# A change to a kernel

A Trainium2 kernel in raw Bass for eight cores. Each change is traced through the code before it is run; then its result is given, and at the end why.

## The inputs

From the reference program:

~~~python
kernel_name = 'mk_xattn_seq_d2_seqx_r4_b6f3cc'
~~~

The reference program's inputs, by name, type and shape, before any split over the cores:

~~~text
x: float32 [8, 512, 256]
ctx_1024: float32 [8, 1601, 256]
mask_SxS_fc0: float32 [512, 512]
L0_xattn_wq: float32 [256, 256]
L0_xattn_wk: float32 [256, 256]
L0_xattn_wv: float32 [256, 256]
L0_xattn_wo: float32 [256, 256]
L0_xattn_bo: float32 [256]
L0_xattn_gq: float32 [256]
L0_xattn_gkv: float32 [256]
L1_xattn_attn_ln_w: float32 [256]
L1_xattn_attn_ln_b: float32 [256]
L1_xattn_q_w: float32 [256, 256]
L1_xattn_q_b: float32 [256]
L1_xattn_k_w: float32 [256, 256]
L1_xattn_v_w: float32 [256, 256]
L1_xattn_v_b: float32 [256]
L1_xattn_o_w: float32 [256, 256]
L1_xattn_o_b: float32 [256]
L1_xattn_cross_ln_w: float32 [256]
L1_xattn_cross_ln_b: float32 [256]
L1_xattn_cq_w: float32 [256, 256]
L1_xattn_cq_b: float32 [256]
L1_xattn_ck_w: float32 [256, 256]
L1_xattn_cv_w: float32 [256, 256]
L1_xattn_cv_b: float32 [256]
L1_xattn_co_w: float32 [256, 256]
L1_xattn_co_b: float32 [256]
L1_xattn_mlp_ln_w: float32 [256]
L1_xattn_mlp_ln_b: float32 [256]
L1_xattn_fc1_w: float32 [1024, 256]
L1_xattn_fc1_b: float32 [1024]
L1_xattn_fc2_w: float32 [256, 1024]
L1_xattn_fc2_b: float32 [256]
~~~

## The kernel

This version passes the check below. Parts that the changes do not touch are left out, as marked.

~~~python
from contextlib import ExitStack
import concourse.bass as bass
import concourse.mybir as mybir
CORES = 8
P = 128
S, D = 512, 256
H, DH = 16, 16
KV = 1601
F = 1024
NHALF = 2
HQ = S // NHALF
HT = HQ // P
GH = 8
NG = H // GH
GW = GH * DH
VH = DH + 1
DC = D // P
FC = F // P
NQT = S // P
KVT = -(-KV // P)
SCALE = DH ** -0.5
EPS_RMS, EPS_LN = 1e-6, 1e-5
NPAR = 2
PW = P // NPAR
PB = GH // 2 // NPAR
# ... lines 26 to 37 left out
NPART = 3
PR = DH * len(K_PARTS)
PH = 4
NPASS = GH // PH
# ... lines 42 to 51 left out
NSLOT = 4
DVE_MASKED, POOL_MASKED = (2,), (0, 3)
ROW_NAMES = ["L0_xattn_gq", "L0_xattn_bo", "L1_xattn_v_b", "L1_xattn_o_b",
# ... lines 55 to 58 left out
PLAIN_COLS = [n for n in COL_NAMES if n != "L1_xattn_fc1_b"]
BOUND_OF = ["L0_xattn_wk", "L0_xattn_wq", "L1_xattn_ck_w", "L1_xattn_cq_w"]
# ... lines 61 to 73 left out
    def __init__(self, sem, unit=1):
        self.sem, self.unit, self.value = sem, unit, 0
# ... lines 76 to 80 left out
        self.bank, self.reader, self.full, self.read, self.before = bank, reader, full, read, before
class Ring:
    def __init__(self, first, full, read):
        self.first, self.full, self.read = first, full, read
        self.count, self.last = 0, [None] * len(full)
# ... lines 86 to 88 left out
        one = Use(self.first + i, reader, self.full[i].next(), self.read[reader][i].next(), self.last[i])
        self.last[i] = one.read
# ... lines 91 to 93 left out
        self.name, self.index, self.keys, self.masked = name, index, keys, masked
# ... lines 95 to 97 left out
        self.chunks = [(c * width, min(width, keys - c * width)) for c in range(self.NCH)]
        self.rows = [min(P, keys - t * P) for t in range(self.KT)]
        self.steps = -(-self.KT // ST)
L0, SELF, CROSS = Stage("L0", 0, KV, False), Stage("self", 1, S, True), Stage("cross", 2, KV, False)
STAGES = (L0, SELF, CROSS)
class MaxItem:
    def __init__(self, of, qt, j, chunk):
        self.of, self.qt, self.j, self.chunk = of, qt, j, chunk
        row = j * HT + qt if of.st.masked else (j % NPAR * PB + j // NPAR) * HT + qt
        self.col = row * of.st.NCH + chunk
# ... lines 108 to 110 left out
        self.st, self.half, self.first = STAGES[n // (NHALF * NG)], n // NG % NHALF, n % NG == 0
# ... lines 112 to 114 left out
        self.slot = n % NSLOT
UNITS = [Unit(n) for n in range(len(STAGES) * NHALF * NG)]
# ... lines 117 to 123 left out
        self.maxima = [MaxItem(self, qt, j, c) for qt, c, j in order]
# ... lines 125 to 128 left out
PASSES = [Pass(n) for n in range(len(UNITS) * NPASS)]
class Job:
    def __init__(self, kind, st=None, half=None, **more):
        self.kind, self.st, self.half, self.more = kind, st, half, more
        self.split = kind in ("key", "query0", "q", "k")
        self.two = kind in ("key", "query0") or kind == "q" and st is SELF
        self.reader = "dve" if kind in ("sums", "out", "max", "fc1_early", "fc2", "key", "query0", "bound", "total") else "act"
    def __getattr__(self, name):
        return self.more[name]
class Slot:
    def __init__(self, step=None, fills=(), smalls=()):
# ... lines 140 to 150 stand in the diff
        slots.append(Slot(None, fills, smalls))
        return slots[-1]
    def steps(some):
        for one in some:
            for i in range(one.st.steps):
                at[one.n, i] = Slot((one, i))
                slots.append(at[one.n, i])
    def near(u, k):
        n = UNITS[u].st.steps
        return at[u * NPASS + k // n, k % n]
    def maxima(one, some):
        some = [x if isinstance(x, tuple) else (x, 1) for x in some]
        total, n, done, taken = sum(x for _, x in some), len(one.maxima), 0, 0
        for slot, weight in some:
            done += weight
            upto = n * done // total
# ... lines 167 to 205 stand in the diff
        at[n - 1, LEAD + 1].smalls.append(Job("max", of=PASSES[n]))
    maxima(PASSES[1], [(x, 4) for x in soon] + [(at[0, i], 5) for i in range(LEAD)])
    at[0, LEAD + 1].smalls.append(Job("max", of=PASSES[1]))
    for n in range(2, 8):
        lead(n)
    for u in (0, 1, 2):
        near(u + 1, 1).smalls.insert(0, Job("sums", unit=UNITS[u]))
    for t, kind in ((0, "oT"), (2, "out"), (4, "hT"), (6, "k"), (8, "q")):
        near(3, t).smalls.append(Job(kind, L0, 0))
    near(3, 10).loads += [("queries", 4), ("queries", 5)]
    for i, (o, chunk) in enumerate((o, chunk) for o in range(DC) for chunk in CROSS.chunks):
# ... lines 217 to 219 left out
    gap(cross_values[0], smalls=[Job("sums", unit=UNITS[3])]).loads.append(("self_ones",))
    gap(cross_values[1], smalls=[Job("oT", L0, 1)])
    gap(*cross_values[2:5], smalls=[Job("out", L0, 1)])
    gap(cross_values[5], smalls=[Job("hT", L0, 1)])
    gap(cross_values[6], smalls=[Job("k", L0, 1)])
    gap(cross_values[7], smalls=[Job("q", L0, 1)]).loads.append(("keys", SELF, 0, 0))
    gap(Job("v", L0, 0), Job("v", L0, 1)).loads.append(("keys", SELF, 1, 0))
    maxima(PASSES[8], [gap(cross_values[8]), gap(cross_values[9])])
    gap(cross_values[10], smalls=[Job("max", of=PASSES[8])])
# ... lines 229 to 247 left out
    near(7, 2).max_late = True
    gap(smalls=[Job("max", of=PASSES[16])])
    soon = [gap(), gap(), gap()]
    steps(PASSES[16:24])
    maxima(PASSES[17], [(x, 4) for x in soon] + [(at[16, i], 5) for i in range(LEAD)])
# ... lines 253 to 257 left out
    for t, job in ((1, Job("sums", unit=UNITS[7])), (2, Job("oT", SELF, 1)), (3, Job("out", SELF, 1)), (5, Job("hT", SELF, 1)),
                   (6, Job("q", SELF, 1))):
# ... lines 260 to 264 left out
    early = [Job("fc1_early", CROSS, 0, m=m) for m in range(0, FC, 2)]
    for i in (0, 1):
        near(11, 5 + i).smalls.append(early[i])
    gap(early[2]).gelu = 0
    gap(early[3], smalls=[Job("sums", unit=UNITS[11])])
    gap(smalls=[Job("oT", CROSS, 1)]).gelu = 1
    gap(smalls=[Job("out", CROSS, 1)])
# ... lines 272 to 277 left out
    for before, slot in zip(slots, slots[1:]):
        slot.prev = before.step
    return slots
def build(nc, a, out):
    ctx = ExitStack()
    with ctx:
        def sb(name, shape, dt=F32):
            return ctx.enter_context(nc.sbuf_tensor(name, shape, dt))
        def sem(name):
            return ctx.enter_context(nc.semaphore(name))
# ... lines 288 to 301 left out
        queries = sb("queries", [P, NSLOT, GH, HQ], BF16)
        queries_h = queries[:, :, :, :].bitcast(F16)[:, :, 0:GH // NPAR]
        values_ctx = sb("values_ctx", [P, NG, KVT, GH, VH])
        values_self = sb("values_self", [P, NG, NQT, GH, VH])
# ... lines 306 to 322 left out
        row = {n: rows[:, i] for i, n in enumerate(ROW_NAMES)}
        cols = sb("cols", [P, len(PLAIN_COLS), DC])
        col = {n: cols[:, i] for i, n in enumerate(PLAIN_COLS)}
        fc1_b = sb("fc1_b", [P, FC])
# ... lines 327 to 337 left out
        bound = sb("bound", [P, 2, 2 * DC])
# ... lines 339 to 341 left out
        total = sb("total", [P, 2])
# ... lines 343 to 345 left out
        NTT = KVT + NQT
# ... lines 347 to 349 left out
        spread = sb("spread", [P, 2, NTT])
        rstd = sb("rstd", [P, NTT])
# ... lines 352 to 363 left out
        c_tok = probs[:, :, :].rearrange("p n e -> p (n e)")[:, 0:KVT * D].rearrange("p (t d) -> p t d", t=KVT)
# ... lines 365 to 380 left out
        SC = {L0: 0, CROSS: 1}
# ... lines 382 to 384 left out
        def keys(st):
            return {L0: keys_l0, SELF: keys_self, CROSS: keys_cross}[st]
        def values(st):
# ... lines 388 to 394 left out
        slots = timeline()
# ... lines 396 to 416 left out
        for slot in slots:
# ... lines 418 to 478 left out
        for slot in slots:
# ... lines 480 to 488 left out
        w_late = sem("weights_loaded")
        masks_loaded, fc_loaded = sem("masks_loaded"), sem("fc_weights_loaded")
        raw_loaded = sem("raw_context_loaded")
        consts_set, ident_made, mean_set = sem("constants_set"), sem("ident_made"), sem("means_set")
        mask_step = sem("mask_split_step")
        bias_made, cross_biased = sem("query_bias_made"), sem("cross_bias_made")
        squared, vec_made, token_max_made = sem("weights_squared"), sem("bound_vectors_made"), sem("token_max_made")
# ... lines 496 to 500 left out
        self_ones, cross_ones = sem("ones_set_self"), sem("ones_set_cross")
        y_stored = sem("y_stored")
        max_step, max_first = signal("max_negated"), signal("max_first_part")
# ... lines 504 to 524 stand in the diff
        late += [("col", n) for n in PLAIN_COLS[2:]]
        n_late = len(late) + 1
        out_w = {L0: w["L0_xattn_wo"], SELF: w["L1_xattn_o_w"], CROSS: w["L1_xattn_co_w"]}
        out_b = {"L0": row["L0_xattn_bo"], "self": row["L1_xattn_o_b"], "cross": row["L1_xattn_co_b"],
                 "mlp": row["L1_xattn_fc2_b"]}
        ln_w = {L0: col["L1_xattn_attn_ln_w"], SELF: col["L1_xattn_cross_ln_w"], CROSS: col["L1_xattn_mlp_ln_w"]}
        ln_b = {L0: col["L1_xattn_attn_ln_b"], SELF: col["L1_xattn_cross_ln_b"], CROSS: col["L1_xattn_mlp_ln_b"]}
# ... lines 532 to 537 left out
        def cut(slot, i, n=4):
# ... lines 539 to 547 left out
        with nc.Block() as block:
            @block.sync
            def _(sp):
                def load_constant(kind, n, loaded):
                    if kind == "w":
                        sp.dma_start(w[n], a[n].rearrange("(c p) o -> p c o", p=P)).then_inc(loaded, 16)
                    if kind == "row":
                        sp.dma_start(row[n], a[n].rearrange("(a d) -> a d", a=1).broadcast_to([P, D])).then_inc(loaded, 16)
                    if kind == "col":
                        sp.dma_start(col[n], a[n + "_col"]).then_inc(loaded, 16)
                def load_piece(i):
                    ts = pieces[i]
                    if i in PX:
# ... lines 561 to 567 stand in the diff
                    k0, k1 = key_pieces[st, g][piece]
                    if st is SELF:
                        for i in range(NXP):
                            sp.wait_ge(*ring_last["x", i][0])
                        sources = [the("k", L0, h) for h in range(NHALF)]
                    else:
                        sources = [one for one in jobs["key", st, None] if one.o == g and k0 <= one.chunk[0] < k1]
                    if st is CROSS and g == 0:
                        sp.wait_ge(*the("total", CROSS).use.full)
                    if st is CROSS and g == NG - 1:
                        sp.wait_ge(*jobs["value", CROSS, None][-1].use.full)
                    for n, i in enumerate(some):
# ... lines 580 to 583 left out
                        src = k_dram[st.index][part, g * GW:(g + 1) * GW, k0:k1]
                        if st is SELF:
                            src = src.rearrange("(h d) t -> d h t", d=DH)
                            dst = keys_self[i * DH:(i + 1) * DH, g * GH:(g + 1) * GH, k0:k1]
                        else:
                            e, r = divmod(i, len(CK_PARTS))
                            src = src.rearrange("(b e d) t -> e d b t", d=DH, e=NPAR)[e]
                            row0 = e * PW + r * DH
                            dst = keys(st)[row0:row0 + DH, g * GH // NPAR:(g + 1) * GH // NPAR, k0:k1]
                        sp.dma_start(dst, src).then_inc(key_at[st, g, k0][0], 16)
                def set_ones(which):
                    if which == "self_ones":
                        for i in range(NXP):
                            sp.wait_ge(*ring_last["x", i][0])
                        src = ones_b[PR:PR + NPART, :].unsqueeze(1).broadcast_to([NPART, H, S])
                        sp.dma_start(keys_self[PR:PR + NPART, :, :], src).then_inc(self_ones, 16)
                    else:
                        sp.wait_ge(*jobs["value", CROSS, None][-1].use.full)
                        for e in range(NPAR):
                            sp.dma_start(cross_flat[e * PW + KP:e * PW + KM, :], l0_flat[e * PW + KP:e * PW + KM, :]).then_inc(cross_ones, 16)
                def load_queries(unit):
# ... lines 605 to 608 left out
                    if unit.st is SELF:
                        for i in Q_ORDER:
# ... lines 611 to 614 left out
                            src = q_dram[SELF.index][unit.half][:, part, unit.g, :].rearrange("(h d) t -> d h t", d=DH)
                            sp.dma_start(queries[i * DH:(i + 1) * DH, unit.slot], src).then_inc(q_loaded[unit.slot].sem, 16)
                        return
                    for r in CQ_ORDER:
# ... lines 619 to 622 left out
                        for e in range(NPAR):
                            src = q_dram[unit.st.index][unit.half][:, part, unit.g, :].rearrange("(b e d) t -> e d b t", d=DH, e=NPAR)[e]
                            row0 = e * PW + r * DH
                            sp.dma_start(queries_h[row0:row0 + DH, unit.slot], src).then_inc(q_loaded[unit.slot].sem, 16)
                def store_parts(job):
                    if job.alone:
                        for part, made in enumerate(job.made_at):
# ... lines 630 to 635 left out
                            src = job.parts[:, part].rearrange("p (o t) -> p o t", o=NG)
                            sp.dma_start(dst, src).then_inc(job.stored_at[part][0], 16)
# ... lines 638 to 647 left out
                def load_max_rows(job):
                    unit, part = job.of.unit, job.of.part
                    sp.wait_ge(*job.use.read)
                    if unit.st is not SELF:
                        n = 2 * PB * HT
                        for e in range(NPAR):
                            d = queries_h[e * PW + KP:e * PW + KM, unit.slot, part * PB:(part + 1) * PB, :]
                            dst = bass.AP(tensor=d.tensor, offset=d.offset, ap=[list(d.ap[0]), [P, PB * HT], [1, P]])
                            sp.dma_start(dst, neg_rows[e * n:(e + 1) * n, :]).then_inc(job.loaded_at[0], 16)
                        return
                    d = queries[PR:PR + NPART, unit.slot, part * PH:(part + 1) * PH, :]
# ... lines 659 to 678 stand in the diff
                        store_parts(job)
                    deferred = [job for job in slot.late() if job.split]
                    for job in slot.jobs():
# ... lines 682 to 686 left out
                            sp.dma_start(out[t0:t0 + P, :], x_cur[:, job.half, job.t]).then_inc(y_stored, 16)
                    for what, *which in slot.loads:
                        if what == "keys":
# ... lines 690 to 698 stand in the diff
                        sp.dma_start(mask_k, a["mask_T"].rearrange("(t p) q -> p t q", p=P)).then_inc(masks_loaded, 16)
                    if slot.step and slot.step[0] is PASSES[2] and slot.step[1] == 4:
                        for c in range(DC):
                            sp.dma_start(c_raw[:, c, :], a["ctx_T"][c * P:(c + 1) * P, :]).then_inc(raw_loaded, 16)
                    if slot.step and slot.step[0] is PASSES[(last_self.n + 1) * NPASS] and slot.step[1] == 1:
# ... lines 704 to 708 left out
            def _(pool):
                nc.gpsimd.memset(neg_half[:, :], -0.5).then_inc(consts_set, 1)
# ... lines 711 to 713 left out
                nc.gpsimd.memset(all_ones[:, :], 1.0).then_inc(consts_set, 1)
                nc.gpsimd.memset(one_col[:, :], 1.0).then_inc(consts_set, 1)
                pool.wait_ge(ident_made, 3)
                pool.wait_ge(consts_set, 3)
                nc.gpsimd.memset(c_one[0:2, :], MAX_UNIT).then_inc(key_ones, 1)
                pool.wait_ge(key_ones, 1)
                nc.gpsimd.memset(ones_b[PR:PR + NPART, :], 1.0).then_inc(key_ones, 1)
                pool.wait_ge(key_ones, 2)
                for m in (ident, ident_b, ident_h):
# ... lines 723 to 740 stand in the diff
                        square(n)
                    for i, n in enumerate(("L1_xattn_cross_ln_w", "L1_xattn_cross_ln_b")):
                        nc.gpsimd.tensor_tensor(bias_sq[:, i, :], col[n], col[n], ALU.mult).then_inc(vec_made, 1)
# ... lines 744 to 747 left out
                    nc.gpsimd.tensor_tensor(bias_sq[:, 0, :], col[n], col[n], ALU.mult).then_inc(vec_made, 1)
                def power(job):
                    s = SC[job.st]
                    pool.wait_ge(*job.bound_at)
                    if job.kind == "bound":
                        nc.gpsimd.tensor_tensor(key_scale[:, s, :], bound[:, s, 0:DC], neg_half[:, 0:DC], ALU.pow).then_inc(power_made.sem, 1)
                    else:
                        nc.gpsimd.tensor_tensor(query_up[:, s:s + 1], total[:, s:s + 1], neg_half[:, 0:1], ALU.pow).then_inc(power_made.sem, 1)
                def start_norm(i):
                    ts = pieces[i]
                    pool.wait_ge(*step_at[i][3])
                    nc.gpsimd.tensor_tensor(rstd[:, ts[0]:ts[-1] + 1], spread[:, 1, ts[0]:ts[-1] + 1],
                                            neg_half[:, ts[0]:ts[-1] + 1], ALU.pow).then_inc(rstd_made.sem, 1)
                def start_x(h):
                    pool.wait_ge(*hat_at[PX[h]])
                    if h == 0:
                        pool.wait_ge(first_loaded["row", "L0_xattn_gq"], 16)
                        pool.wait_ge(first_loaded["row", "L0_xattn_bo"], 16)
                    nc.gpsimd.tensor_tensor(x_cur[:, h], x_res[:, h], row["L0_xattn_gq"].unsqueeze(1).broadcast_to([P, HT, D]),
                                            ALU.mult).then_inc(xn_made, 1)
                    pool.wait_ge(xn_made, h + 1)
                    pool.wait_ge(*the("xturn", L0, h).use.full)
                    nc.gpsimd.tensor_tensor(x_res[:, h], x_cur[:, h], out_b["L0"].unsqueeze(1).broadcast_to([P, HT, D]),
                                            ALU.add).then_inc(res_made.sem, 1)
# ... lines 772 to 780 left out
                power(the("bound", L0))
                start_norm(2)
                power(the("total", L0))
                for i in range(3, len(pieces) - 1):
                    start_norm(i)
# ... lines 786 to 794 stand in the diff
                        add_mask(slot, c)
                    for job in slot.mids + slot.smalls:
                        if job.kind in ("bound", "total"):
# ... lines 798 to 804 left out
                    for job in slot.fills:
                        if job.kind == "query0" and job.half:
                            start_x(job.half)
                        if job.kind == "v":
                            pool.wait_ge(*job.use.read)
                            for t in range(HT):
                                dst = values_self[:, :, job.half * HT + t, :, 0:DH]
                                last = nc.gpsimd.tensor_tensor(dst, dst, by_head(row["L1_xattn_v_b"]), ALU.add)
                            last.then_inc(biased.sem, 1)
                        if job.kind == "value" and job.st is CROSS:
                            pool.wait_ge(*job.use.read)
                            for i, t in enumerate(job.ts):
                                r = CROSS.rows[t]
# ... lines 818 to 824 stand in the diff
                        pool.wait_ge(*jobs["value", L0, None][-1].use.full)
                        nc.gpsimd.tensor_scalar(mask_rest, mask_k, MASK_FLOOR, None, ALU.max).then_inc(mask_step, 1)
                        for k in range(NPART):
# ... lines 828 to 833 left out
            def _(dve):
# ... lines 835 to 837 left out
                def start_norm(i):
                    ts = pieces[i]
                    t0, t1 = ts[0], ts[-1] + 1
                    dve.wait_ge(piece_loaded[i], 16)
                    settle(dve, "dve")
                    for t in ts:
                        src, r = tile_src[t]
                        last = nc.vector.bn_stats(stats[0:r, t, :], src)
                    last.then_inc(norm_step.sem, 1)
                    dve.wait_ge(*step_at[i][0])
                    settle(dve, "dve")
                    for t in ts:
                        src, r = tile_src[t]
                        last = nc.vector.bn_aggr(mean_var[0:r, t, :], stats[0:r, t, :])
                    last.then_inc(norm_step.sem, 1)
                    dve.wait_ge(*step_at[i][1])
                    nc.vector.tensor_tensor(spread[:, 0, t0:t1], mean_var[:, t0:t1, 0], mean_var[:, t0:t1, 0], ALU.mult).then_inc(norm_step.sem, 1)
# ... lines 855 to 866 stand in the diff
                        f, p = job.proj[:, 0:cw], job.parts[:, :, 0:cw]
                        dve.wait_ge(*job.use.read)
                        nc.vector.tensor_tensor(f, f, p[:, 0, :], ALU.subtract).then_inc(rest_step.sem, 1)
# ... lines 870 to 879 left out
                    if job.kind == "key":
                        nc.vector.scalar_tensor_tensor(out=job.parts[:, 1, 0:cw], in0=b[:, 0:cw], scalar=key_scale[:, s, job.o:job.o + 1],
                                                       in1=job.parts[:, 0, 0:cw], op0=ALU.mult, op1=ALU.subtract).then_inc(parts_made.sem, 1)
# ... lines 883 to 894 left out
                def take_bound(job):
# ... lines 896 to 899 left out
                    if job.st is L0:
                        nc.vector.tensor_scalar(out_q, b[:, DC:2 * DC], D * SCALE ** 2, None, ALU.mult).then_inc(scale_step.sem, 1)
                        dve.wait_ge(*scale_step.next())
                        nc.vector.tensor_scalar(out_k, b[:, 0:DC], k_unit, TINY, ALU.mult, ALU.add).then_inc(use.read[0], 1)
                    else:
                        nc.vector.tensor_scalar(token_max[:, 1:2], b[:, 2 * DC:2 * DC + 1], k_unit, None, ALU.mult).then_inc(scale_step.sem, 1)
# ... lines 906 to 994 left out
                def small(job):
# ... lines 996 to 1011 left out
                    if job.kind == "sums":
# ... lines 1013 to 1020 left out
                        nc.vector.tensor_tensor(dst, v[:, :, :, 0:DH], recip[:, :, :].unsqueeze(3).broadcast_to([P, HT, GH, DH]),
                                                ALU.mult).then_inc(use.read[0], 1)
# ... lines 1023 to 1046 left out
                def tail_hat(job):
                    dve.wait_ge(*job.rstd_at)
# ... lines 1049 to 1055 left out
                def rest(job):
                    if job.split:
                        last_parts(job)
                    if job.kind == "bound" and job.st is CROSS:
                        scale_keys(job)
                    if job.kind == "total" and job.st is CROSS:
                        scale_queries(job)
# ... lines 1063 to 1089 stand in the diff
                    steps = [(split, k) for k in range(5 if split.st is SELF else 3)] if split else []
                    if steps:
                        split_maxima(*steps.pop(0))
                    take_maxima(cut(slot, 0), steps)
# ... lines 1094 to 1116 left out
            def _(act):
# ... lines 1118 to 1121 left out
                def exps(slot, slot_before, held):
# ... lines 1123 to 1130 left out
                    def exp(c):
# ... lines 1132 to 1135 left out
                        else:
                            r = rows_of(c)
                            nc.scalar.activation(weights_of(c), bank(use)[0:r], ACT.Exp,
                                                 scale=score_scale[0:r, SC[one.st]:SC[one.st] + 1]).then_inc(use.read[0], 1)
# ... lines 1140 to 1167 left out
                def work(job):
# ... lines 1169 to 1177 left out
                    if job.kind == "turn":
                        act.wait_ge(first_loaded["col", "L0_xattn_gkv"], 16)
                        t0, t1 = job.ts[0] * P, min(job.ts[-1] * P + P, KV)
                        nc.scalar.activation(c_norm[:, job.c, t0:t1], b[:, 0:t1 - t0], ACT.Copy,
                                             scale=col["L0_xattn_gkv"][:, job.c:job.c + 1]).then_inc(use.read[0], 1)
                    if job.split:
# ... lines 1184 to 1189 left out
                        if job.kind == "q" and job.st is L0:
                            if job is the("q", L0, 0):
                                act.wait_ge(bias_made, 1)
                            for dst in (job.proj, job.parts[:, 0]):
                                for o in range(DC):
                                    last = nc.scalar.activation(dst[:, o * HQ:(o + 1) * HQ], b[:, o * HQ:(o + 1) * HQ], ACT.Identity,
                                                                bias=q_bias[:, o:o + 1], scale=SCALE)
                            last.then_inc(use.read[0], 1)
                        elif job.kind == "q":
                            if job is the("q", SELF, 0):
                                act.wait_ge(cross_biased, 1)
                            for dst in (job.proj, job.parts[:, 0]):
                                for o in range(DC):
                                    last = nc.scalar.activation(dst[:, o * HQ:(o + 1) * HQ], b[:, o * HQ:(o + 1) * HQ], ACT.Identity,
                                                                bias=cross_bias[:, o:o + 1], scale=query_scale[:, SC[CROSS], o:o + 1])
# ... lines 1205 to 1207 left out
                        elif job.kind == "k":
                            nc.scalar.activation(job.proj[:, 0:cw], b[:, 0:cw], ACT.Copy)
                            nc.scalar.activation(job.parts[:, 0, 0:cw], b[:, 0:cw], ACT.Copy).then_inc(use.read[0], 1)
                        elif job.kind == "key":
                            if job is jobs["key", job.st, None][0]:
                                act.wait_ge(keys_scaled[job.st], 1)
                            nc.scalar.activation(job.parts[:, 0, 0:cw], b[:, 0:cw], ACT.Copy,
                                                 scale=key_scale[:, SC[job.st], job.o:job.o + 1]).then_inc(hi_made.sem, 1)
                        else:
                            act.wait_ge(queries_scaled[L0], 1)
                            for o in range(DC):
                                last = nc.scalar.activation(job.parts[:, 0, o * HQ:(o + 1) * HQ], b[:, o * HQ:(o + 1) * HQ], ACT.Copy,
                                                            scale=query_scale[:, SC[L0], o:o + 1])
# ... lines 1221 to 1232 left out
                    if job.kind == "oT":
# ... lines 1234 to 1236 left out
                        nc.scalar.activation(oT[:, :, :].rearrange("p c t -> p (c t)"), b, ACT.Copy).then_inc(use.read[0], 1)
                    if job.kind == "hT":
                        if job.st is L0:
                            act.wait_ge(*the("query0", L0, job.half).use.full)
                        else:
                            act.wait_ge(*the("q", STAGES[job.st.index - 1], job.half).use.full)
                        if job.st is SELF:
                            act.wait_ge(*the("v", L0, job.half).use.full)
                        for c in range(DC):
                            last = nc.scalar.activation(hT[:, job.half, c, :], b[:, c * HQ:(c + 1) * HQ], ACT.Identity,
                                                        bias=ln_b[job.st][:, c:c + 1], scale=ln_w[job.st][:, c:c + 1])
                        last.then_inc(use.read[0], 1)
                    if job.kind == "fc1":
                        for i in range(2):
# ... lines 1251 to 1258 stand in the diff
                    elif last_masked:
                        masked_exp(last_masked, POOL_MASKED[1])
                    last_masked = slot if slot.step and slot.pooled else None
                    if slot.prev and slot.prev[0].part == NPASS - 1 and slot.prev[1] == slot.prev[0].st.steps - 1:
                        move_sums(slot.prev[0].unit)
                    for job in slot.late():
                        if slot.step and job.kind == "key":
                            held.append(job)
                        else:
                            work(job)
                    if slot.gelu is not None:
                        n = FC // 2
                        act.wait_ge(*jobs["fc1_early", CROSS, 0][(slot.gelu + 1) * n // 2 - 1].use.read)
# ... lines 1272 to 1274 left out
            def _(pe):
# ... lines 1276 to 1315 left out
                def make_maxima(some):
                    for item in some:
# ... lines 1318 to 1335 left out
                        nc.tensor.matmul(bank(use)[:, 0:cw], queries[0:PR, unit.slot, j, qt * P:(qt + 1) * P],
                                         keys(st)[0:PR, unit.g * GH + j, c0:c0 + cw], start=True, stop=True).then_inc(use.full[0], 1)
                def weighted_sums(one, i, which=range(ST)):
                    unit, st, of, part = one.unit, one.st, slot_of[one.n, i], one.part
                    tiles = one.tiles(i)
                    for c, use in enumerate(of.uses):
                        if c // TB in which:
                            pe.wait_ge(*(of.pooled[c][1] if c in of.pooled else use.read))
                    if i == 0 and part == 0 and 0 in which:
                        if unit.n:
                            pe.wait_ge(*o_at[unit.n - 1])
                        if st is CROSS and unit.half == 0 and unit.g == 0:
                            pe.wait_ge(*jobs["value", CROSS, None][-1].biased_at)
# ... lines 1349 to 1362 left out
                def work(job):
# ... lines 1364 to 1366 left out
                    if job.kind == "xturn":
                        pe.wait_ge(*hat_at[PX[job.half]])
                        for c in range(DC):
# ... lines 1370 to 1376 stand in the diff
                    if job.kind in ("key", "value"):
                        if job.st is L0:
                            upto = job.chunk[0] + job.chunk[1] if job.kind == "key" else job.ts[-1] * P + L0.rows[job.ts[-1]]
                            pe.wait_ge(first_loaded["w", "L0_xattn_wk" if job.kind == "key" else "L0_xattn_wv"], 16)
                            need = [one for one in jobs["turn", L0, None] if one.ts[0] * P < upto]
                            pe.wait_ge(*need[-1].use.read)
                        else:
                            pe.wait_ge(raw_loaded, 16 * DC)
                            pe.wait_ge(w_late, 16 * n_late)
                    if job.kind == "bound":
                        pe.wait_ge(squared, 2 if job.st is L0 else 4)
                        pe.wait_ge(vec_made, 2 if job.st is L0 else 5)
                        pe.wait_ge(consts_set, 3)
# ... lines 1390 to 1426 left out
                    if job.kind == "v" or job.kind == "out":
                        if job.kind == "v":
                            pe.wait_ge(*the("hT", job.st, job.half).use.read)
                            src, wt = hT[:, job.half], w["L1_xattn_v_w"]
                        else:
                            pe.wait_ge(w_late, 16 * n_late)
                            pe.wait_ge(*the("oT", job.st, job.half).use.read)
                            src, wt = oT, out_w[job.st]
# ... lines 1435 to 1524 left out
    for name, value in inputs.items():
        value = np.asarray(value)
# ... lines 1527 to 1536 left out
        elif name in ROW_NAMES:
# ... lines 1538 to 1542 left out
    for name, value in list(laid.items()) + [(n, v[0]) for n, v in per_core.items()]:
# ... lines 1544 to 1550 left out
~~~

## The check

Each version is built for the chip and then run in the instruction-level simulator with its race detector on. The run must end, and the outputs must be finite and agree with the reference within bounds. A version can fail by a data race, a semaphore race, a deadlock, NaN or inf, wrong values, a read of memory that it has not written, or a refusal by the build. The simulator fills memory that was never written with NaN and refuses most reads of bytes that still belong to an earlier tile.

## Change 1, to the kernel above

~~~diff
--- before.py
+++ after.py
@@ -140,11 +140,14 @@
         self.step, self.prev = step, None
         self.maxima, self.max_end, self.max_late = [], None, False
         self.mids, self.smalls, self.fills = [], list(smalls), list(fills)
-        self.gelu, self.loads, self.norm_x, self.hat_x, self.set_ones = None, [], False, False, False
+        self.gelu, self.loads, self.hats = None, [], []
+        self.norm_x, self.bias, self.start_x, self.bounds = False, False, False, False
     def jobs(self):
         return self.mids + self.smalls + self.fills
     def late(self):
         return self.smalls + self.fills
+T_GROUPS = [list(range(i, min(i + 4, KVT))) for i in range(0, KVT, 4)]
+PX = (0, 1 + len(T_GROUPS))
 def timeline():
     slots, at = [], {}
     def gap(*fills, smalls=()):
@@ -167,39 +170,49 @@
             slot.maxima += one.maxima[taken:upto]
             taken = upto
         some[-1][0].max_end = one
-    t_groups = [list(range(i, min(i + 4, KVT))) for i in range(0, KVT, 4)]
-    gap(Job("bound", L0))
-    gap(Job("xturn", L0, 0))
-    for c in range(DC):
-        gap(Job("turn", L0, c=c, ts=t_groups[0]))
-    gap(Job("total", L0))
-    gap(Job("query0", L0, 0))
-    for i, chunk in enumerate(L0.chunks):
-        if i + 1 < len(t_groups):
-            turns = [gap(Job("turn", L0, c=c, ts=t_groups[i + 1])) for c in range(DC)]
-            if i == 1:
-                turns[1].loads.append(("queries", 0))
-            if i == 2:
-                turns[1].loads.append(("keys", L0, 0, 0))
-        gap(Job("key", L0, o=0, chunk=chunk))
-    last = [gap(Job("key", L0, o=1, chunk=chunk)) for chunk in L0.chunks]
-    last[0].loads.append(("keys", L0, 0, 1))
-    last[2].norm_x = last[3].hat_x = True
+    gap(Job("xturn", L0, 0)).hats.append(PX[0])
+    gap(Job("bound", L0)).hats.append(1)
+    def turn(i):
+        return [gap(Job("turn", L0, c=c, ts=T_GROUPS[i])) for c in range(DC)]
+    def key(o, i):
+        return gap(Job("key", L0, o=o, chunk=L0.chunks[i]))
+    turn(0)
+    gap(Job("total", L0)).hats.append(2)
+    turn(1)
+    key(0, 0)
+    gap(Job("query0", L0, 0)).hats.append(3)
+    key(0, 1)
+    turn(2)[0].loads.append(("queries", 0))
+    key(0, 2).hats.append(4)
+    turn(3)[0].loads.append(("keys", L0, 0, 0))
+    key(0, 3)
+    key(1, 0).norm_x = True
+    key(1, 1).loads.append(("keys", L0, 0, 1))
+    key(1, 2)
+    key(1, 3)
     values = [Job("value", L0, ts=[t]) for t in range(KVT)]
-    first = [gap(values[i]) for i in range(8)]
-    maxima(PASSES[0], first)
-    first[1].set_ones = True
-    gap(smalls=[Job("max", of=PASSES[0])]).loads += [("queries", 1), ("keys", L0, 1, 0)]
-    soon = [gap(value) for value in values[8:11]]
+    for one in values[0:5]:
+        gap(one)
+    slots[-1].loads += [("queries", 1), ("keys", L0, 1, 0)]
+    slots[-1].hats.append(PX[1])
+    maxima(PASSES[0], [gap(values[5 + i // 2]) if i % 2 else gap() for i in range(8)])
+    gap(smalls=[Job("max", of=PASSES[0])]).loads += [("row", 0), ("row", 1), ("late", 0, 8)]
+    soon = [gap(), gap(values[9])]
     steps(PASSES[0:8])
-    for i in (0, 1):
-        at[0, i].fills.append(values[11 + i])
+    at[0, 0].start_x = True
+    at[1, 0].bounds = True
+    at[2, 0].bias = True
+    for i in (0, 1, 2):
+        at[0, i].fills.append(values[10 + i])
+    at[0, 5].loads.append(("late", 8, 16))
+    at[1, 1].loads.append(("late", 16, 24))
+    near(0, 9).loads.append(("late", 24, 99))
     near(0, 3).fills.append(Job("xturn", L0, 1))
     near(0, 5).fills.append(Job("query0", L0, 1))
-    near(0, 7).loads += [("queries", 2), ("queries", 3)]
-    near(0, 9).smalls.append(Job("bound", CROSS))
-    near(0, 11).smalls.append(Job("total", CROSS))
-    LEAD, SHARE = 2, (5, 5, 5, 5, 5, 5, 2)
+    near(0, 8).loads += [("queries", 2), ("queries", 3)]
+    near(1, 1).smalls.append(Job("bound", CROSS))
+    near(1, 3).smalls.append(Job("total", CROSS))
+    LEAD, SHARE = 3, (5, 5, 5, 5, 5, 5, 2)
     def lead(n):
         steps = PASSES[n].st.steps
         maxima(PASSES[n], [(at[n - 2 + i // steps, i % steps], SHARE[i % steps]) for i in range(LEAD, LEAD + steps)])
@@ -504,21 +517,19 @@
         max_rest, max_second = signal("max_rest"), signal("max_second_part")
         recip_made = signal("reciprocals_made")
         gelu_done = sem("early_gelu_done")
-        waited = {"dve": sem("vector_waited"), "sp": sem("sync_waited")}
+        waited = {"dve": sem("vector_waited"), "sp": sem("sync_waited"), "act": sem("scalar_waited")}
         def settle(eng, name):
             eng.sem_inc(waited[name], 1)
         tile_src = [(c_tok[0:L0.rows[t], t, :], L0.rows[t]) for t in range(KVT)]
         tile_src += [(x_res[:, t // HT, t % HT, :], P) for t in range(NQT)]
         x_tiles = [[KVT + h * HT + t for t in range(HT)] for h in range(NHALF)]
-        t_groups = [list(range(i, min(i + 4, KVT))) for i in range(0, KVT, 4)]
-        pieces = [x_tiles[0]] + t_groups + [x_tiles[1]]
-        PX = (0, len(pieces) - 1)
+        pieces = [x_tiles[0]] + T_GROUPS + [x_tiles[1]]
         piece_loaded = [sem(f"tokens_loaded{i}") for i in range(len(pieces))]
         norm_step, rstd_made, piece_hat = signal("norm_step"), signal("rstd_made"), signal("hat_made")
         step_at = [[norm_step.next() for _ in range(4)] for _ in pieces]
         rstd_at = [rstd_made.next() for _ in pieces]
         hat_at = [piece_hat.next() for _ in pieces]
-        early = [("w", "L0_xattn_wk"), ("col", "L0_xattn_gkv"), ("w", "L0_xattn_wq"), ("col", "L0_xattn_gq"), ("w", "L0_xattn_wv"),
+        early = [("w", "L0_xattn_wk"), ("w", "L0_xattn_wq"), ("col", "L0_xattn_gkv"), ("col", "L0_xattn_gq"), ("w", "L0_xattn_wv"),
                  ("row", "L0_xattn_gq"), ("row", "L0_xattn_bo")]
         first_loaded = {one: sem(f"loaded_{one[0]}_{one[1]}") for one in early}
         late = [("w", n) for n in W_NAMES] + [("row", n) for n in ROW_NAMES[2:]]
@@ -561,7 +572,7 @@
                         h = PX.index(i)
                         sp.dma_start(x_res[:, h], a["x"][h * HQ:(h + 1) * HQ, :].rearrange("(t p) d -> p t d", p=P)).then_inc(piece_loaded[i], 16)
                     elif L0.rows[ts[-1]] == P:
-                        sp.dma_start(c_tok[:, ts[0]:ts[-1] + 1, :], a["ctx"][ts[0] * P:(ts[-1] + 1) * P, :].rearrange("(t p) d -> p t d", p=P)).then_inc(piece_loaded[i], 16)
+                        sp.dma_start(c_tok[:, ts[0]:ts[-1] + 1, :], a["ctx"][ts[0] * P:(ts[-1] + 1) * P, :].rearrange("(p t) d -> p t d", p=P)).then_inc(piece_loaded[i], 16)
                     else:
                         sp.dma_start(c_tok[0:L0.rows[ts[0]], ts[0], :], a["ctx"][ts[0] * P:KV, :]).then_inc(piece_loaded[i], 16)
                 def load_keys(st, g, piece, some=range(len(K_PARTS))):
@@ -659,20 +670,21 @@
                     dst = bass.AP(tensor=d.tensor, offset=d.offset, ap=[list(d.ap[0]), [P, MAX_ROWS], [1, P]])
                     sp.dma_start(dst, max_rows[0:NPART * MAX_ROWS, :]).then_inc(job.loaded_at[0], 16)
                 load_piece(0)
-                for one in early[:4]:
-                    load_constant(*one, first_loaded[one])
+                load_constant(*early[0], first_loaded[early[0]])
+                load_constant(*early[1], first_loaded[early[1]])
                 for i in range(1, len(pieces) - 1):
                     load_piece(i)
-                for one in early[4:]:
-                    load_constant(*one, first_loaded[one])
+                load_constant(*early[4], first_loaded[early[4]])
                 load_piece(len(pieces) - 1)
                 sp.wait_ge(key_ones, 1)
                 for e in range(NPAR):
                     src = c_one[0:2, :].unsqueeze(1).broadcast_to([2, NB, KV])
                     sp.dma_start(keys_l0[e * PW + KP:e * PW + KM, :, :], src).then_inc(l0_ones, 16)
-                for one in late:
-                    load_constant(*one, w_late)
-                sp.dma_start(fc1_b[:, :], a["L1_xattn_fc1_b_col"]).then_inc(w_late, 16)
+                def load_late(i0, i1):
+                    for one in late[i0:i1]:
+                        load_constant(*one, w_late)
+                    if i1 > len(late):
+                        sp.dma_start(fc1_b[:, :], a["L1_xattn_fc1_b_col"]).then_inc(w_late, 16)
                 deferred = []
                 for n, slot in enumerate(slots):
                     for job in deferred:
@@ -690,9 +702,14 @@
                             load_keys(*which)
                         elif what == "queries":
                             load_queries(UNITS[which[0]], *which[1:])
+                        elif what == "late":
+                            load_late(*which)
+                        elif what == "row":
+                            one = early[5 + which[0]]
+                            load_constant(*one, first_loaded[one])
                         else:
                             set_ones(what)
-                    if slot.step and slot.step[0].n == 1 and slot.step[1] == 0:
+                    if slot.step and slot.step[0].n == 3 and slot.step[1] == 0:
                         sp.wait_ge(*jobs["value", L0, None][-1].use.full)
                         sp.wait_ge(l0_ones, 16 * NPAR)
                         sp.dma_start(mask_q, a["mask"].rearrange("(t p) k -> p t k", p=P)).then_inc(masks_loaded, 16)
@@ -723,18 +740,17 @@
                     nc.gpsimd.affine_select(out=m[:, :], in_=m[:, :], compare_op=ALU.not_equal, fill=1.0, base=0,
                                             pattern=[[-1, P]], channel_multiplier=1).then_inc(ident_made, 1)
                 pool.wait_ge(consts_set, 3)
-                def set_ones():
-                    for v in (values_ctx, values_self):
-                        nc.gpsimd.memset(v[:, :, :, :, DH:VH], 1.0).then_inc(consts_set, 1)
+                for v in (values_ctx, values_self):
+                    nc.gpsimd.memset(v[:, :, :, :, DH:VH], 1.0).then_inc(consts_set, 1)
                 def square(n):
                     nc.gpsimd.tensor_tensor(w_sq[n], w[n], w[n], ALU.mult).then_inc(squared, 1)
                 def first_bounds():
+                    for n in BOUND_OF[:2]:
+                        pool.wait_ge(first_loaded["w", n], 16)
+                        square(n)
                     for i, n in enumerate(("L0_xattn_gkv", "L0_xattn_gq")):
                         pool.wait_ge(first_loaded["col", n], 16)
                         nc.gpsimd.tensor_tensor(bound_vec[:, i, :], col[n], col[n], ALU.mult).then_inc(vec_made, 1)
-                    for n in BOUND_OF[:2]:
-                        pool.wait_ge(first_loaded["w", n], 16)
-                        square(n)
                 def cross_bounds():
                     pool.wait_ge(w_late, 16 * n_late)
                     for n in BOUND_OF[2:]:
@@ -786,9 +802,9 @@
                 for slot in slots:
                     if slot.norm_x:
                         start_norm(PX[1])
-                    if slot.set_ones:
+                    if slot.start_x:
                         start_x(0)
-                        set_ones()
+                    if slot.bounds:
                         cross_bounds()
                     pooled = list(slot.pooled) if slot.step else []
                     for c in pooled:
@@ -818,7 +834,7 @@
                                 dst = values_ctx[0:r, :, t, :, 0:DH]
                                 last = nc.gpsimd.tensor_tensor(dst, dst, by_head(row["L1_xattn_cv_b"][0:r]), ALU.add)
                             last.then_inc(biased.sem, 1)
-                    if slot.step and slot.step[0].n == 1 and slot.step[1] == 2:
+                    if slot.step and slot.step[0].n == 3 and slot.step[1] == 2:
                         pool.wait_ge(masks_loaded, 32)
                         for i in range(NCP):
                             pool.wait_ge(*ring_last["c", i][0])
@@ -855,12 +871,6 @@
                     dve.wait_ge(*step_at[i][2])
                     nc.vector.scalar_tensor_tensor(out=spread[:, 1, t0:t1], in0=spread[:, 0, t0:t1], scalar=EPS_RMS, in1=mean_var[:, t0:t1, 1],
                                                    op0=ALU.add, op1=ALU.add).then_inc(norm_step.sem, 1)
-                def start_hat(i):
-                    dve.wait_ge(*rstd_at[i])
-                    for t in pieces[i]:
-                        src, r = tile_src[t]
-                        last = nc.vector.tensor_scalar(src, src, rstd[0:r, t:t + 1], None, ALU.mult)
-                    last.then_inc(piece_hat.sem, 1)
                 def last_parts(job):
                     cw = job.width
                     if not job.two:
@@ -1063,27 +1073,20 @@
                     if job.kind == "out":
                         tail_hat(job)
                 start_norm(0)
-                start_hat(0)
                 start_norm(1)
                 take_bound(the("bound", L0))
-                start_hat(1)
                 scale_keys(the("bound", L0))
                 start_norm(2)
                 take_total(the("total", L0))
-                start_hat(2)
                 scale_queries(the("total", L0))
-                start_norm(3)
                 for i in range(3, len(pieces) - 1):
-                    if i + 2 < len(pieces):
-                        start_norm(i + 1)
-                    start_hat(i)
+                    start_norm(i)
                 nc.vector.tensor_reduce(token_max[:, 0:1], spread[:, 1, 0:KVT], AX.X, ALU.max).then_inc(token_max_made, 1)
                 deferred, split = [], None
                 for slot in slots:
                     if slot.norm_x:
                         start_norm(PX[1])
-                    if slot.hat_x:
-                        start_hat(PX[1])
+                    if slot.bias:
                         dve.wait_ge(w_late, 16 * n_late)
                         nc.vector.tensor_scalar(q_bias[:, :], col["L1_xattn_q_b"], SCALE, None, ALU.mult).then_inc(bias_made, 1)
                     adds = list(slot.masked) if slot.step else []
@@ -1251,8 +1254,19 @@
                             last = nc.scalar.activation(h1[:, job.half, job.m + i, :], b[:, i * HQ:(i + 1) * HQ], ACT.Gelu,
                                                         bias=fc1_b[:, job.m + i:job.m + i + 1])
                         last.then_inc(use.read[0], 1)
+                def start_hat(i):
+                    act.wait_ge(*rstd_at[i])
+                    settle(act, "act")
+                    for t in pieces[i]:
+                        src, r = tile_src[t]
+                        last = nc.scalar.activation(src, src, ACT.Copy, scale=rstd[0:r, t:t + 1])
+                    last.then_inc(piece_hat.sem, 1)
+                for one, n in ((early[2], "L0_xattn_gkv"), (early[3], "L0_xattn_gq")):
+                    nc.scalar.dma_start(col[n], a[n + "_col"]).then_inc(first_loaded[one], 16)
                 last_masked, held = None, []
                 for slot in slots:
+                    for i in slot.hats:
+                        start_hat(i)
                     if slot.step:
                         exps(slot, last_masked, held)
                         held = []
@@ -1370,7 +1384,7 @@
                             for t in range(HT):
                                 mm = nc.tensor.transpose(b[:, c * HQ + t * P:c * HQ + (t + 1) * P], x_res[:, job.half, t, c * P:(c + 1) * P], ident[:, :])
                     if job.kind == "turn":
-                        pe.wait_ge(*hat_at[1 + t_groups.index(job.ts)])
+                        pe.wait_ge(*hat_at[1 + T_GROUPS.index(job.ts)])
                         for i, t in enumerate(job.ts):
                             r = L0.rows[t]
                             mm = nc.tensor.transpose(b[:, i * P:i * P + r], c_tok[0:r, t, job.c * P:(job.c + 1) * P], ident[0:r, 0:r])
~~~

### Trace

1. The hunks, in order.
- Slot gains `hats`, `norm_x`, `bias`, `start_x`, `bounds`; `T_GROUPS` and `PX` become module names.
- `timeline()` reorders the L0 prologue, moves query, key, row and late loads into slots, and sets LEAD to 3.
- `waited` gains "act", and `early` is reordered.
- The ctx load changes from `(t p)` to `(p t)`.
- SP start-up: gkv and gq columns leave SP, rows 5 and 6 and all late loads move into slots, and the mask load moves from pass 1 to pass 3.
- Pool: the ones memset comes early, `first_bounds` is reordered, and `start_x(0)` and `cross_bounds` move. The mask split moves to pass 3.
- DVE: `start_hat` goes away and the prologue order changes; the q_bias op moves to `slot.bias`.
- ACT gains `start_hat` and two column DMAs. PE uses `T_GROUPS`.

2. Token order. Does `(p t)` give wrong values? KVT = 13, so the groups are tiles 0-3, 4-7, 8-11 and 12. The first three hold 512 tokens each, and token p*4+t now sits at partition p, tile t. L0 keys and L0 values both come from `c_norm`, turned from `c_tok`, so both are permuted alike. L0 is built with masked False, and a softmax sum over keys ignores key order. Tile 12 (65 rows) keeps its plain load. CROSS reads `c_raw` from `ctx_T` for keys and values alike. The CROSS bound takes a maximum over the tokens of each partition and sums these over the partitions; the new order can change that sum, but it stays at least the maximum over all tokens. The values hold.

3. Early constants. `early` is now wk, wq, gkv, gq, wv, row gq, row bo. SP loads indices 0, 1 and 4; ACT loads 2 and 3 with `nc.scalar.dma_start`; slot loads `("row", 0)` and `("row", 1)` load 5 and 6. All seven are loaded once, each with its own semaphore. `start_x(0)`, at `at[0, 0]`, waits for the two rows, issued by SP in the gap before. This closes.

4. Late constants. The slices 0-8, 8-16, 16-24 and 24-99 cover the list; `fc1_b` goes with the last because 99 exceeds the length. It would be loaded twice only with fewer than 24 entries; the name lists are left out. Every visible consumer waits for the full `16 * n_late`.

5. Does the later `w_late` block a cycle? SHARE has seven entries, so L0 has 7 steps, and `near(0, 9)` is `at[1, 2]`. Pool stops at `at[1, 0]` in `cross_bounds` until SP reaches `at[1, 2]`. SP's work before that is the stores and loads of query0 half 1 and the max rows, which come from PE, ACT and DVE. Pool's `start_x(1)` is at `at[0, 5]`, before the stop. DVE stops for `w_late` only at `at[2, 0]`. The CROSS bound is at `at[2, 1]`, after both. No cycle is visible.

6. Prologue progress. ACT runs hat 0 in slot 0 (rstd 0 needs only DVE `start_norm(0)` and Pool). PE does xturn, then bound, which DVE takes after `start_norm(1)`. `turn(0)` needs hat 1, `turn(1)` needs hat 2, given at the total's slot. Pool's `start_norm(2)` follows `power(bound)`, as DVE's `start_norm(2)` follows `take_bound`. DVE takes total before piece 3, and PE's total precedes any turn of piece 3. PX[1] is normed at the `key(1, 0)` slot, hatted at the fifth value slot, before xturn half 1. This runs forward.

7. The moved mask block carried `sp.wait_ge(*jobs["value", L0, None][-1].use.full)`. The `c_raw` load at `PASSES[2]`, step 4 used to come behind it on SP and now comes before. Is the order lost? The last value is at `at[0, 2]`. The max job of PASSES[3], at `at[1, 4]`, makes SP wait for `job.use.read`, a DVE increment after later PE matmuls. The Trainium skill's TensorE page says matmuls complete in program order, so that wait also covers the value matmul. The order survives by another path.

8. ACT's new hat: it waits `rstd_at[i]`, which Pool gives after `step_at[i][3]`, after DVE's reads of the tile by `bn_stats`. The activation is Copy with a per-partition SBUF scale, a form that the turn job already uses. PE waits `hat_at`. For `c_tok`, which lies in `probs`, the turns come before the first exp on the same ACT queue. This closes.

9. The removed DVE `start_hat` took `dve.wait_ge(*rstd_at[i])` with it. What else did that wait order? The prologue now ends:
`for i in range(3, len(pieces) - 1): start_norm(i)`
`nc.vector.tensor_reduce(token_max[:, 0:1], spread[:, 1, 0:KVT], AX.X, ALU.max)`
With six pieces the loop runs i = 3 and 4. Piece 4 is [12], so the last instruction of `start_norm(4)` is `scalar_tensor_tensor(out=spread[:, 1, 12:13], ...)`, incrementing `norm_step` to `step_at[4][3]`. The next DVE instruction is the reduce, reading columns 0 to 12.

10. Is there a wait between? The last DVE wait is `step_at[4][2]`, which stands for the square into `spread[:, 0]`, not for the write of `spread[:, 1]`. In the old order `start_hat(4)` waited `rstd_at[4]`; Pool makes that after `pool.wait_ge(*step_at[4][3])`, so the write had landed. That path is gone. Column 8-11 of piece 3 is also visited: its final write was incremented before piece 4's steps, and `step_at[4][0]` and later values on the same `norm_step` counter cover it. Column 12 alone is uncovered.

11. Does the in-order DVE queue order it? The Trainium skill's VectorE page says the DRAIN does not make a same-engine read-after-write safe and that AWS's compiler treats such a pair as needing a semaphore. The kernel follows this elsewhere: it waits `step_at[i][0]`, `[1]` and `[2]` between its own DVE steps, and `scale_step.next()` between two DVE ops. So the write of column 12 and the reduce's read are an unordered pair.

12. Weighing: this pair occurs on every schedule and early, before any slot on DVE. The other places close, except the left-out name lists. Values could come out right in simulation, but the race detector should report the access to `spread` first.

Verdict before the run: it fails with a data race (chance of passing: 10 in 100).

### Result

The version failed with a data race.

~~~text
RaceCondition: Single-core race (core 0)
READ(spread) without proper synchronization with prior op WRITE(spread) which is DVE instruction #52, but this READ is only synchronized with DVE instructions through #51.
Prior Instruction I-840 : DVE TensorScalarPtr wait:S[norm_step]>=19 out=[dt.float32@spread_set+29:[[34, 128], [1, 1]]] in=[dt.float32@spread_set+12:[[34, 128], [1, 1]], 0.000001, dt.float32@mean_var_set+25:[[34, 128], [2, 1]]] op0=AluOpType.add reverse0=False op1=AluOpType.add reverse1=False apply_transpose=False is_tensor_scalar_addr=False is_scalar_tensor_tensor=True is_tensor_tensor_scan=False negate_second_output=False  update:S[norm_step]++1
Current Instruction I-841 : DVE TensorReduce out=[dt.float32@token_max_set:[[2, 128], [1, 1]]] in=[dt.float32@spread_set+17:[[34, 128], [1, 13]]] op=AluOpType.max axis=AxisListType.X  update:S[token_max_made]++1
~~~

## Trying a fix

Steps 9 to 11 found this fault. I-840 is the last write of `start_norm(4)`, column 12 of `spread[:, 1]`; its wait for `norm_step` 19 is `step_at[4][2]`. I-841 reads all 13 columns without waiting for 20, `step_at[4][3]`. The repair adds that wait.

~~~diff
--- before.py
+++ after.py
@@ -1082,4 +1082,5 @@
                 for i in range(3, len(pieces) - 1):
                     start_norm(i)
+                dve.wait_ge(*step_at[len(pieces) - 2][3])
                 nc.vector.tensor_reduce(token_max[:, 0:1], spread[:, 1, 0:KVT], AX.X, ALU.max).then_inc(token_max_made, 1)
                 deferred, split = [], None
~~~

The wait asks for 20 counts, four from each of pieces 0 to 4, all given by earlier DVE instructions, so it can neither stall for good nor miss a column. No count or buffer changes. The remaining risk is a second fault behind the first, in the moved loads, the `LEAD` of 3 or a left-out line that leaned on the removed DVE waits; the printed paths show none. Chance of passing: 85 in 100.

The patched version failed with a data race.

~~~text
RaceCondition: Single-core race (core 0)
WRITE(fc1_b) without proper synchronization with prior op WRITE(fc1_b) that updates weights_loaded to 368, but this WRITE only waited on weights_loaded >= 256. Both are SDMA packets (numbered per (queue, engine) ring, over the whole run, in the order their producers registered them): prior is packets on HWDGE queue of SP (qSPDynamicHW) engines 0,1,2,3,4,5,6,7,8,9,10,11,12,13,14,15 (#79 on engine 0); current is packets on HWDGE queue of SP (qSPDynamicHW) engines 0,1,2,3,4,5,6,7,8,9,10,11,12,13,14,15 (#92 on engine 0): same ring (engine 0), but no packet from #79 up to (not including) #92 carrie [cut]
[cut]
~~~

### A second try, on top of the first

The first fault is gone; the message now names `fc1_b`, a fault the first one hid. Two SP loads write it with no ordering between them. The prior write brings `weights_loaded` to 368, which is 23 times 16: 22 entries of `late`, then `fc1_b`. The later write is covered only to 256, the 16 loads of the first two slices. The message is cut after that. In `load_late`, `if i1 > len(late):` holds for slice 16 to 24, as 24 exceeds 22, and again for 24 to 99, which has no entries but loads `fc1_b` once more. Step 4 set that condition: fewer than 24 entries. The repair is to load `fc1_b` in one slice only. Testing that the list's end lies inside the slice does this for any length and keeps the four loads of the change.

~~~diff
--- before.py
+++ after.py
@@ -684,5 +684,5 @@
                     for one in late[i0:i1]:
                         load_constant(*one, w_late)
-                    if i1 > len(late):
+                    if i0 <= len(late) < i1:
                         sp.dma_start(fc1_b[:, :], a["L1_xattn_fc1_b_col"]).then_inc(w_late, 16)
                 deferred = []
~~~

With 22 entries the test holds for 16 to 24 alone, so `fc1_b` is written once and `weights_loaded` ends at 368, the full `16 * n_late` that consumers wait for. Slice 24 to 99 issues nothing, and the weights are complete from `at[1, 1]`, so no wait gets longer. What remains is a third fault further on, such as the moved mask and `c_raw` loads over left-out buffers. Chance of passing: 80 in 100.

The patched version passed the check.

The pass confirms both edits together: the check found nothing behind the double load. The patched version was not run on a chip. The patch cures both faults and adds no order beyond the one missing wait. It gives up nothing that the change set out to do, but "keeps the four loads of the change" is too much, since the fourth slice, at `at[1, 2]`, now issues nothing, and `fc1_b` comes with the third. "For any length" is too wide as well: the last slice ends at 99, so the new test loads `fc1_b` once for a list of up to 98 entries and never for a longer one. "The weights are complete from `at[1, 1]`" holds for their issue only: they have landed when `weights_loaded` reaches 368. The first try's "the printed paths show none" passed over `if i1 > len(late):`, of which step 4 had already said that it fires twice with fewer than 24 entries. The first edit was run alone and cleared the first message; the second was not run without the first.

## Why change 1 failed

First race: the rule behind step 11 is that a DVE read of what an earlier DVE instruction wrote needs a wait or an explicit drain. Before the change, `start_hat(4)` gave that order: its wait for `rstd_at[4]` came through Pool's wait for `step_at[4][3]`. A chip could read column 12 stale; that was not run, and the stale reads that the VectorE page measured are of other instruction pairs.

Second race: in one ring a write after an earlier write is not ordered, and nothing is ordered across engines. The skill's DMA page leaves only the completion semaphore, waited for in full. Before the change one loop over `late` was followed by a single `fc1_b` load. Both writes carry the same bytes from the same source, so their order alone would not change `fc1_b`; the count is what can do harm. The repeat adds 16 to `w_late` beyond `16 * n_late`, and no wait orders those increments against the counted ones beyond 256. The same page warns that the early completions of one DMA can fill the count for another. A consumer on a chip could thus start before its weights have landed; that was not run either.

The trace in hindsight. Steps 9 to 11 decided the first race, and they hold.

Step 4 came near the second. Its bound, fewer than 24 entries, is right, but "`fc1_b` goes with the last because 99 exceeds the length" is false here: with the 22 entries that the second run shows, `if i1 > len(late):` fires for 24 and for 99. The step left open a question that step 12 then set aside as the left-out name lists.

Step 5 says that Pool stops until SP reaches `at[1, 2]`. With 22 entries the full count is already issued at `at[1, 1]`. Its conclusion, no cycle, is borne out by the pass of the patched version in the simulator.

Step 1 is false where it says that Slot gains `norm_x`: the old Slot had it already, and what goes is `hat_x` and `set_ones`. Query and key loads also stood in slots before and only change slots. Step 3 is loose: the two rows are loaded three slots before `at[0, 0]`, not in the slot just before it.

Step 7 names the wrong pass. The job is put at `at[n - 1, LEAD + 1]`, so with LEAD 3 the max job at `at[1, 4]` is that of `PASSES[2]`, and that of `PASSES[3]` is at `at[2, 4]`. Its conclusion stands, since `at[1, 4]` lies after the last value and before the `c_raw` load. The slips in steps 1, 3, 5 and 7 bear on neither race.

To carry over. When a block moves to another engine, list each wait that leaves with it and check what later instructions of the old engine, here a reduce over the last-written column, relied on it. When a list is cut into slices, check that a load tied to its end is issued by exactly one slice for every length that the list can have.
